# Prologue of the GNN kernel: the three-way bf16 split of the layer-0 queries moves from VectorE fill slots to a GpSimd loop, and the chunk normalisation loses its fills

A Trainium2 kernel in raw Bass, reviewed for correctness before it was run.

## The reference

~~~python
import numpy as np
import jax
import jax.numpy as jnp
def _softmax(x, axis=-1):
    return jax.nn.softmax(x, axis=axis)
def _gelu(x):
    return jax.nn.gelu(x, approximate=True)
def _silu(x):
    return jax.nn.silu(x)
def _sigmoid(x):
    return jax.nn.sigmoid(x)
def _layernorm(x, axis=-1, eps=1e-05):
    m = jnp.mean(x, axis=axis, keepdims=True)
    v = jnp.var(x, axis=axis, keepdims=True)
    return (x - m) / jnp.sqrt(v + eps)
def _scatter_add(tgt, idx, src, axis=0):
    return tgt.at[idx].add(src)
def _segment_sum(src, seg, n):
    return jax.ops.segment_sum(src, seg, n)
kernel_name = 'mk_gnn_preln_d1_gnn_r8_248974'
def setup_inputs(seed: int=0):
    np.random.seed(seed)
    _w = jnp.asarray
    def _rec_inputs():
        import jax
        import jax.numpy as jnp
        _gk = jax.random.key(seed)
        x = -0.0005121 + 1.001 * jax.random.normal(jax.random.fold_in(_gk, 1), (12500, 64), jnp.float32)
        src = jax.random.randint(jax.random.fold_in(_gk, 2), (200000,), 0, 12500, jnp.int32)
        dst = jax.random.randint(jax.random.fold_in(_gk, 3), (200000,), 0, 12500, jnp.int32)
        _o = jnp.argsort(dst, stable=True)
        src = src[_o]
        dst = dst[_o]
        edge_attr_64 = -9.77346e-05 + 0.999888 * jax.random.normal(jax.random.fold_in(_gk, 11), (200000, 64), jnp.float32)
        return (x, src, dst, edge_attr_64)
    x, src, dst, edge_attr_64 = _rec_inputs()
    def _L0_gnn_setup():
        import jax, jax.numpy as jnp
        import numpy as np
        N, E, D, H, L = (6250, 100000, 64, 4, 2)
        DH = D // H
        def layer_norm(h, g, b, eps=1e-05):
            mu = h.mean(-1, keepdims=True)
            var = ((h - mu) ** 2).mean(-1, keepdims=True)
            return (h - mu) / jnp.sqrt(var + eps) * g + b
        def exphormer_layer(h, edge_attr, src, dst, p):
            wq, wk, we, wv, wo, bo, g1, be1, w1, b1, w2, b2, g2, be2 = p
            n = h.shape[0]
            Qh = (h @ wq).reshape(n, H, DH)
            Kh = (h @ wk).reshape(n, H, DH)
            Vh = (h @ wv).reshape(n, H, DH)
            Eh = (edge_attr @ we).reshape(-1, H, DH)
            s = jnp.sum(Kh[src] * Qh[dst] * Eh, axis=-1, keepdims=True) / np.sqrt(DH)
            score = jnp.exp(jnp.clip(s, -5.0, 5.0))
            msg = Vh[src] * score
            wV = jax.ops.segment_sum(msg, dst, num_segments=n)
            Z = jax.ops.segment_sum(score, dst, num_segments=n)
            h_attn = (wV / (Z + 1e-06)).reshape(n, D)
            h1 = layer_norm(h + (h_attn @ wo + bo), g1, be1)
            ffn = jax.nn.relu(h1 @ w1 + b1) @ w2 + b2
            return layer_norm(h1 + ffn, g2, be2)
        key = jax.random.key(seed)
        ks = jax.random.split(key, 16)
        s = 1.0 / np.sqrt(D)
        inp = {'x': jax.random.normal(ks[0], (N, D), jnp.float32), 'edge_attr': jax.random.normal(ks[1], (E, D), jnp.float32), 'edge_index': jax.random.randint(ks[2], (2, E), 0, N, jnp.int64), 'WQ': jax.random.normal(ks[3], (L, D, D), jnp.float32) * s, 'WK': jax.random.normal(ks[4], (L, D, D), jnp.float32) * s, 'WE': jax.random.normal(ks[5], (L, D, D), jnp.float32) * s, 'WV': jax.random.normal(ks[6], (L, D, D), jnp.float32) * s, 'WO': jax.random.normal(ks[7], (L, D, D), jnp.float32) * s, 'bO': jnp.zeros((L, D), jnp.float32), 'ln1_g': jnp.ones((L, D), jnp.float32), 'ln1_b': jnp.zeros((L, D), jnp.float32), 'W1': jax.random.normal(ks[8], (L, D, 2 * D), jnp.float32) * s, 'b1': jnp.zeros((L, 2 * D), jnp.float32), 'W2': jax.random.normal(ks[9], (L, 2 * D, D), jnp.float32) * (1.0 / np.sqrt(2 * D)), 'b2': jnp.zeros((L, D), jnp.float32), 'ln2_g': jnp.ones((L, D), jnp.float32), 'ln2_b': jnp.zeros((L, D), jnp.float32)}
        return inp
    _L0_gnn_all = _L0_gnn_setup()
    _L0_gnn_in = {k: v for k, v in _L0_gnn_all.items() if k in ('WQ', 'WK', 'WE', 'WV', 'WO', 'bO', 'ln1_g', 'ln1_b', 'W1', 'b1', 'W2', 'b2', 'ln2_g', 'ln2_b')}
    del _L0_gnn_all
    return {'x': x, 'src': src, 'dst': dst, 'edge_attr_64': edge_attr_64, 'L0_gnn_WQ': _L0_gnn_in['WQ'], 'L0_gnn_WK': _L0_gnn_in['WK'], 'L0_gnn_WE': _L0_gnn_in['WE'], 'L0_gnn_WV': _L0_gnn_in['WV'], 'L0_gnn_WO': _L0_gnn_in['WO'], 'L0_gnn_bO': _L0_gnn_in['bO'], 'L0_gnn_ln1_g': _L0_gnn_in['ln1_g'], 'L0_gnn_ln1_b': _L0_gnn_in['ln1_b'], 'L0_gnn_W1': _L0_gnn_in['W1'], 'L0_gnn_b1': _L0_gnn_in['b1'], 'L0_gnn_W2': _L0_gnn_in['W2'], 'L0_gnn_b2': _L0_gnn_in['b2'], 'L0_gnn_ln2_g': _L0_gnn_in['ln2_g'], 'L0_gnn_ln2_b': _L0_gnn_in['ln2_b']}
def reference(x, src, dst, edge_attr_64, L0_gnn_WQ, L0_gnn_WK, L0_gnn_WE, L0_gnn_WV, L0_gnn_WO, L0_gnn_bO, L0_gnn_ln1_g, L0_gnn_ln1_b, L0_gnn_W1, L0_gnn_b1, L0_gnn_W2, L0_gnn_b2, L0_gnn_ln2_g, L0_gnn_ln2_b):
    import jax
    import jax.numpy as jnp
    def _L0_gnn_ref(x, edge_attr, edge_index, WQ, WK, WE, WV, WO, bO, ln1_g, ln1_b, W1, b1, W2, b2, ln2_g, ln2_b):
        import jax, jax.numpy as jnp
        import numpy as np
        N, E, D, H, L = (6250, 100000, 64, 4, 2)
        DH = D // H
        def layer_norm(h, g, b, eps=1e-05):
            mu = h.mean(-1, keepdims=True)
            var = ((h - mu) ** 2).mean(-1, keepdims=True)
            return (h - mu) / jnp.sqrt(var + eps) * g + b
        def exphormer_layer(h, edge_attr, src, dst, p):
            wq, wk, we, wv, wo, bo, g1, be1, w1, b1, w2, b2, g2, be2 = p
            n = h.shape[0]
            Qh = (h @ wq).reshape(n, H, DH)
            Kh = (h @ wk).reshape(n, H, DH)
            Vh = (h @ wv).reshape(n, H, DH)
            Eh = (edge_attr @ we).reshape(-1, H, DH)
            s = jnp.sum(Kh[src] * Qh[dst] * Eh, axis=-1, keepdims=True) / np.sqrt(DH)
            score = jnp.exp(jnp.clip(s, -5.0, 5.0))
            msg = Vh[src] * score
            wV = jax.ops.segment_sum(msg, dst, num_segments=n)
            Z = jax.ops.segment_sum(score, dst, num_segments=n)
            h_attn = (wV / (Z + 1e-06)).reshape(n, D)
            h1 = layer_norm(h + (h_attn @ wo + bo), g1, be1)
            ffn = jax.nn.relu(h1 @ w1 + b1) @ w2 + b2
            return layer_norm(h1 + ffn, g2, be2)
        src = edge_index[0]
        dst = edge_index[1]
        h = x
        for l in range(L):
            p = (WQ[l], WK[l], WE[l], WV[l], WO[l], bO[l], ln1_g[l], ln1_b[l], W1[l], b1[l], W2[l], b2[l], ln2_g[l], ln2_b[l])
            h = exphormer_layer(h, edge_attr, src, dst, p)
        return h
    edge_index = jnp.stack([src, dst])
    h = jnp.maximum(_layernorm(x, axis=-1), 0.0)
    x = x + _L0_gnn_ref(h, edge_attr_64, edge_index, L0_gnn_WQ, L0_gnn_WK, L0_gnn_WE, L0_gnn_WV, L0_gnn_WO, L0_gnn_bO, L0_gnn_ln1_g, L0_gnn_ln1_b, L0_gnn_W1, L0_gnn_b1, L0_gnn_W2, L0_gnn_b2, L0_gnn_ln2_g, L0_gnn_ln2_b)
    return x
_drawn_inputs = setup_inputs
def setup_inputs(seed=0):
    import zlib
    import numpy as np
    out = dict(_drawn_inputs(seed))
    spreads = {'L0_gnn_bO': (0.0, 0.1),
     'L0_gnn_ln1_g': (1.0, 0.2),
     'L0_gnn_ln1_b': (0.0, 0.1),
     'L0_gnn_b1': (0.0, 0.1),
     'L0_gnn_b2': (0.0, 0.1),
     'L0_gnn_ln2_g': (1.0, 0.2),
     'L0_gnn_ln2_b': (0.0, 0.1)}
    factors = {}
    for name, (base, spread) in spreads.items():
        noise = np.random.default_rng([zlib.crc32(name.encode()), seed]).standard_normal(out[name].shape)
        drawn = base * np.exp(spread * noise) if base else spread * noise
        out[name] = jnp.asarray(drawn.astype(out[name].dtype))
    for name, factor in factors.items():
        out[name] = (out[name] * factor).astype(out[name].dtype)
    return out
~~~

## The kernel before

This version passed the check below.

Parts that the change does not touch are left out, as marked.

~~~python
from contextlib import ExitStack
import numpy as np
import concourse.bass as bass
from concourse import mybir
F32 = mybir.dt.float32
BF16 = mybir.dt.bfloat16
I32 = mybir.dt.int32
ALU = mybir.AluOpType
ACT = mybir.ActivationFunctionType
X = mybir.AxisListType.X
P = 128
N, E, D, H, L = 12500, 200000, 64, 4, 2
DH = D // H
HID = 2 * D
EPS = 1e-5
TILES = 8
RING = 4
PAIR = 2
GE = TILES * P
ITERS = -(-E // (RING * GE))
GROUPS = ITERS * RING
EDGE_TILES = GROUPS * TILES
EP = GROUPS * GE
WINDOWS = PAIR * ITERS
ITEMS = ITERS - 1
LAST = ITEMS - 1
QUAD = 2 * PAIR
CH = 14
CHUNKS = WINDOWS // CH
HALVES = ((0, 8), (8, 6))
assert WINDOWS % CH == 0
NP_ = WINDOWS * P
assert NP_ >= N and GROUPS % 2 == 0
LAG = 2
WIN = 80
Q_ROWS = NP_ + P
DUMP = NP_ + P
S_ROWS = NP_ + 2 * P
SW = D + H
CREDIT = 4
NEWTON = 3
RSQRT_MAGIC = float(0x5F3759DF)
GATHER_PASSES = 6
assert (ITERS - 1) % GATHER_PASSES == 0
LAST_TILES = -(-E // P) - (GROUPS - 1) * TILES
assert 0 < LAST_TILES <= TILES
IDX_AHEAD = RING
def done(n):
    return n + (CREDIT + 1)
def gnn(nc, x, src, dst, base, edge_attr_t, wkvq, we, wo, bo, g1, be1, w1, b1, w2, b2, g2, be2, out):
    ctx = ExitStack()
    with ctx:
        def sb(name, shape, dt=F32):
            return ctx.enter_context(nc.sbuf_tensor(name, shape, dt))
        def bank(name, shape, dt=F32):
            return ctx.enter_context(nc.psum_tensor(name, shape, dt))
        def sem(name):
            return ctx.enter_context(nc.semaphore(name))
        kv_table = [nc.dram_tensor(f"kv_table{l}", (NP_, 2 * D), F32).ap() for l in range(L)]
        q_table = [nc.dram_tensor(f"q_table{l}", (Q_ROWS, 3 * D), BF16).ap() for l in range(L)]
        sums = [nc.dram_tensor(f"sums{l}", (S_ROWS, SW), F32).ap() for l in range(L)]
# ... lines 62 to 243 left out
        pool_passed = sem("pool_passed")
        pe_passed = sem("pe_passed")
        g_indexed = sem("g_indexed")
        g_attr_loaded = sem("g_attr_loaded")
        g_gathered = [sem(f"g_gathered{l}") for l in range(L)]
        g_step = sem("g_step")
        g_projected = sem("g_projected")
        g_clipped = sem("g_clipped")
        g_scored = sem("g_scored")
        g_msg_ready = sem("g_msg_ready")
        g_summed = sem("g_summed")
        g_sum_ready = sem("g_sum_ready")
        g_added = [sem(f"g_added{l}") for l in range(L)]
        ZERO_FILLS = 4
        DIVIDE_STEPS = 2
        RSQRT_STEPS = 4 + 3 * NEWTON
        NORM_STEPS = 1 + 4 + RSQRT_STEPS + 3 + 1
        SPLIT_STEPS = 3
        CHUNK_STEPS = 3 + RSQRT_STEPS
        G_STEPS = 11
        block = ctx.enter_context(nc.Block())
        def window_rows(table, first, w):
            return table[bass.ds(first * P, w * P), :].rearrange("(w p) c -> p w c", p=P)
        @block.sync
        def _(sp):
            sp.dma_start(x_all[:, 0:CH], x[:, 0:CH]).then_inc(x_loaded[0], 16)
            sp.wait_ge(pool_consts, 2)
            for half in range(2):
                sp.dma_start(wkvq_sb[half * D:(half + 1) * D, :, half * 3 * D:(half + 1) * 3 * D],
                             wkvq.rearrange("l k n -> k l n")).then_inc(kvq_weights_loaded, 16)
            sp.dma_start(x_all[:, CH:WINDOWS], x[:, CH:WINDOWS]).then_inc(x_loaded[1], 16)
            sp.dma_start(src_all[:], src).then_inc(indices_loaded, 16)
            sp.dma_start(dst_all[:], dst).then_inc(indices_loaded, 16)
            sp.dma_start(base_all[:], base.partition_broadcast(P)).then_inc(indices_loaded, 16)
            for half in range(2):
                on = slice(half * D, (half + 1) * D)
                sp.dma_start(we_sb[on, :, on], we.rearrange("l k n -> k l n")).then_inc(weights_loaded, 16)
            sp.dma_start(wo_sb[0:D], wo.rearrange("l k n -> k l n")).then_inc(weights_loaded, 16)
            sp.dma_start(wo_sb[D:D + 1], bo.unsqueeze(0)).then_inc(weights_loaded, 16)
            sp.dma_start(w1_sb[:], w1.rearrange("l k n -> k l n")).then_inc(weights_loaded, 16)
            sp.dma_start(b1_sb[:], b1).then_inc(weights_loaded, 16)
            sp.dma_start(w2_sb[:], w2.rearrange("l k n -> k l n")).then_inc(weights_loaded, 16)
# ... lines 286 to 293 left out
            with sp.Fori(0, CHUNKS) as c:
                for half, (w0, w) in enumerate(HALVES):
                    sp.wait_ge(c_kvq_ready, done(c * (CH // 2) + (w0 + w) // 2 - 1))
                    sp.dma_start(window_rows(kv_table[0], c * CH + w0, w), c_kvq[:, w0:w0 + w, 0:2 * D])\
                        .then_inc(c_kv_stored[half], 16)
                for half, (w0, w) in enumerate(HALVES):
                    sp.wait_ge(c_split_ready, done(2 * c + half))
                    sp.dma_start(window_rows(q_table[0], c * CH + w0, w), c_split[:, w0:w0 + w])\
                        .then_inc(c_q_stored[half], 16)
            def zero_sums(l):
                part = S_ROWS // ZERO_FILLS
# ... lines 305 to 322 left out
            def wait_q_table(l):
                if l == 0:
                    for stored in c_q_stored:
                        sp.wait_ge(stored, 16 * (CHUNKS + 1))
                else:
                    sp.wait_ge(q_stored, 16 * (l * ITEMS + 1))
# ... lines 329 to 352 left out
                            sp.wait_ge(g_projected, l * EDGE_TILES + 4 * q + (t + 1))
                            sp.sem_inc(sp_passed, 1)
                    sp.wait_ge(g_added[l], 16 * EDGE_TILES)
                    with sp.Fori(0, LAST) as j:
                        load_nsum(l, j, None)
                    load_nsum(l, LAST, None, QUAD)
        @block.gpsimd
        def _(pool):
            nc.gpsimd.memset(wkvq_sb[:], 0.0).then_inc(pool_consts, 1)
            nc.gpsimd.memset(we_sb[:], 0.0).then_inc(pool_consts, 1)
            nc.gpsimd.memset(zeros[:], 0.0).then_inc(pool_consts, 1)
            nc.gpsimd.memset(ones[:], 1.0).then_inc(pool_consts, 1)
            nc.gpsimd.memset(carry[:], 0.0).then_inc(pool_consts, 1)
            nc.gpsimd.memset(attn_t[:], 1.0).then_inc(pool_consts, 1)
            nc.gpsimd.iota(iota_i[:], [[1, P]], base=0, channel_multiplier=0).then_inc(pool_consts, 1)
            nc.gpsimd.iota(part_i[:], [[0, 1]], base=0, channel_multiplier=1).then_inc(pool_consts, 1)
            nc.gpsimd.iota(limit_i[:], [[PAIR * P, ITERS - LAG]], base=PAIR * P, channel_multiplier=0)\
                .then_inc(pool_consts, 1)
            def wait_kv_table(l):
                if l == 0:
                    for stored in c_kv_stored:
                        pool.wait_ge(stored, 16 * (CHUNKS + 1))
                else:
                    pool.wait_ge(kv_stored, 16 * (l * ITEMS + 1))
            pool.wait_ge(flag_ready, 1)
            bad = pool.value_load(flag[0:1, 0:1], min_val=0, max_val=P)
            with pool.If(bad < 1):
                for l in range(L):
                    wait_kv_table(l)
                    def gather_group(n, s, tiles=TILES):
                        pool.wait_ge(src_staged, done(n))
                        pool.wait_ge(msg_ready, done(n - RING))
                        pool.sem_inc(pool_passed, 1)
                        for t in range(tiles):
                            nc.gpsimd.indirect_dma_start(
                                out=kv[:, s, t, :], out_offset=None, in_=kv_table[l][:, :],
                                in_offset=bass.IndirectOffsetOnAxis(ap=src_slot[:, s, t:t + 1], axis=0),
# ... lines 390 to 396 left out
            with pool.Else():
                for l in range(L):
                    wait_kv_table(l)
                    if l == 0:
                        for stored in c_q_stored:
                            pool.wait_ge(stored, 16 * (CHUNKS + 1))
                    else:
                        pool.wait_ge(q_stored, 16 * (l * ITEMS + 1))
                    pool.wait_ge(q_pad_zeroed, 16 * L)
                    pool.wait_ge(sums_zeroed[l], 16 * ZERO_FILLS)
                    with pool.Fori(0, EDGE_TILES) as t:
                        n = l * EDGE_TILES + t
                        pool.wait_ge(g_indexed, n + 1)
                        pool.sem_inc(pool_passed, 1)
                        nc.gpsimd.indirect_dma_start(
                            out=g_kv[:], out_offset=None, in_=kv_table[l][:, :],
                            in_offset=bass.IndirectOffsetOnAxis(ap=g_src[:, 0:1], axis=0)).then_inc(g_gathered[l], 16)
                        nc.gpsimd.indirect_dma_start(
                            out=g_q3[:], out_offset=None, in_=q_table[l][:, :],
                            in_offset=bass.IndirectOffsetOnAxis(ap=g_dst[:, 0:1], axis=0)).then_inc(g_gathered[l], 16)
                        pool.wait_ge(g_sum_ready, n + 1)
                        pool.sem_inc(pool_passed, 1)
                        nc.gpsimd.indirect_dma_start(
                            out=sums[l][:, :], out_offset=bass.IndirectOffsetOnAxis(ap=g_to[:, 0:1], axis=0),
                            in_=g_sum[:], in_offset=None, compute_op=ALU.add).then_inc(g_added[l], 16)
                        pool.wait_ge(g_added[l], 16 * (t + 1))
                        pool.sem_inc(pool_passed, 1)
        @block.tensor
        def _(pe):
# ... lines 426 to 429 left out
            def turn_attn(m, w):
                pe.wait_ge(attn_ready, done(m))
                pe.sem_inc(pe_passed, 1)
                for k in range(w):
                    last = pe.transpose(nt_bank[0:D, k * P:(k + 1) * P], attn[:, k, :], ident[:])
                last.then_inc(attn_turned, 1)
            def project_attn(l, m, b, w):
                if l + 1 < L:
                    pe.wait_ge(kvq_staged, done(b))
                pe.wait_ge(attn_t_ready, done(m))
                for k in range(w):
                    last = pe.matmul(no_bank[:, k * D:(k + 1) * D], attn_t[:, k * P:(k + 1) * P], wo_sb[:, l, :],
                                     start=True, stop=True)
                last.then_inc(attn_projected, 1)
            def turn_h1(m, w):
                pe.wait_ge(h1_ready, done(m))
                pe.sem_inc(pe_passed, 1)
                for k in range(w):
                    last = pe.transpose(nt_bank[0:D, k * P:(k + 1) * P], h1[:, k, :], ident[:])
                last.then_inc(h1_turned, 1)
            def project_hidden(l, m, w):
                pe.wait_ge(h1_t_ready, done(m))
                pe.matmul(hid_bank[:, 0:w * P], w1_sb[:, l, :], h1_t[:, 0:w * P], start=True, stop=True).then_inc(hid_ready, 1)
            def project_ffn(l, m, w):
                pe.wait_ge(relu_ready, done(m))
                for k in range(w):
                    last = pe.matmul(ffn_of(w)[:, k * D:(k + 1) * D], hid[:, k * P:(k + 1) * P], w2_sb[:, l, :],
                                     start=True, stop=True)
                last.then_inc(ffn_ready, 1)
            def turn_h2(m, w):
                pe.wait_ge(h2_ready, done(m))
                pe.sem_inc(pe_passed, 1)
                for k in range(w):
                    last = pe.transpose(nt_bank[0:D, k * P:(k + 1) * P], h2[:, k, :], ident[:])
                last.then_inc(h2_turned, 1)
            def project_kvq(l, m, a, w):
                pe.wait_ge(h2_t_ready, done(m))
                pe.wait_ge(attn_used, done(a))
                pe.wait_ge(kvq_staged, done(m - 1))
                for k in range(w):
                    o = (no_bank, hid_bank)[k // PAIR][:, (k % PAIR) * 3 * D:(k % PAIR + 1) * 3 * D]
                    last = pe.matmul(o, h2_t[:, k * P:(k + 1) * P], wkvq_sb[0:D, l + 1, 0:3 * D], start=True, stop=True)
                last.then_inc(kvq_projected, 1)
            def turn_onehot(s, n):
                pe.wait_ge(onehot_built, done(n))
                pe.wait_ge(onehot_t_ready, done(n - 1))
                for t in range(TILES):
                    last = pe.transpose(t_bank[:, t, :], onehot[:, s % RING, t, :], ident_b[:])
                last.then_inc(onehot_turned, 1)
            def project_edges(l, i, s, n):
                pe.wait_ge(attr_loaded[s], 16 * (l * ITERS + i + 1))
                pe.wait_ge(key_used, done(n - 1))
                for t in range(TILES // 2):
                    last = pe.matmul(e_bank[:, t::TILES // 2, :], attr[:, s, t * P:(t + 1) * P], we_sb[:, l, :],
                                     start=True, stop=True)
                last.then_inc(edge_projected, 1)
            def spread_query(l, i, s, n):
                pe.wait_ge(onehot_t_ready, done(n))
                pe.wait_ge(q_win_loaded[s % 2], 16 * (2 * (l * ITERS + i) + s // 2 + 1))
                pe.wait_ge(query_used, done(n - 1))
                for t in range(TILES):
                    for k in range(3):
                        last = pe.matmul(q_bank[:, t, :], onehot_t[:, s % 2, t, :], q_win[:, s % 2, k * D:(k + 1) * D],
                                         start=(k == 0), stop=(k == 2))
                last.then_inc(query_spread, 1)
            def sum_group(s, n):
                pe.wait_ge(carry_onehot_built, done(n))
# ... lines 497 to 499 left out
                for t in range(TILES):
                    for k in range(3):
                        last = pe.matmul(acc, onehot[:, s % RING, t, :], msg3[:, s % 2, k, t, :],
                                         start=False, stop=(t == TILES - 1 and k == 2))
                last.then_inc(group_summed, 1)
            pe.wait_ge(dve_consts, 4)
            with pe.Fori(0, CHUNKS) as c:
                pe.wait_ge(c_h_ready, done(c))
                pe.sem_inc(pe_passed, 1)
                for half, (w0, w) in enumerate(HALVES):
                    for k in range(w // 2):
                        last = pe.transpose((nt_bank, acc_bank)[half][:, k * P:(k + 1) * P],
                                            c_h[:, w0 + 2 * k:w0 + 2 * k + 2, :].rearrange("p w d -> p (w d)"), ident[:])
                    last.then_inc(c_turned, 1)
                pe.wait_ge(kvq_weights_loaded, 32)
                for half, (w0, w) in enumerate(HALVES):
                    pe.wait_ge(c_h_t_ready, done(2 * c + half))
                    for k in range(w0 // 2, (w0 + w) // 2):
                        pe.wait_ge(c_kvq_ready, done(c * (CH // 2) + k - 3))
                        pe.matmul(kvq_banks[k % 4][:, 0:6 * D], c_h_t[:, k * P:(k + 1) * P], wkvq_sb[:, 0, :],
                                  start=True, stop=True).then_inc(c_projected, 1)
            pe.wait_ge(weights_loaded, 16 * 12)
            pe.wait_ge(bad_ready, 1)
            pe.matmul(nt_bank[0:1, 0:1], chk[:, 7:8], ones[:, 0:1], start=True, stop=True).then_inc(bad_summed, 1)
            pe.wait_ge(flag_ready, 1)
            bad = pe.value_load(flag[0:1, 0:1], min_val=0, max_val=P)
            with pe.If(bad < 1):
                turn_onehot(0, 0)
                for l in range(L):
                    def one_pass(i, edges=True, first=True, second=True, start=False, last_pass=False,
                                 w=PAIR):
                        m = l * ITEMS + i - LAG
# ... lines 532 to 591 left out
        def _(act):
# ... lines 593 to 610 left out
            def store_kv(l, j, m, w):
# ... lines 612 to 614 left out
                for k in range(w // PAIR):
                    last = nc.scalar.copy(kvq[:, k * PAIR:(k + 1) * PAIR, :].rearrange("p w c -> p (w c)"),
                                          (no_bank, hid_bank)[k][:, 0:PAIR * 3 * D])
                last.then_inc(kvq_staged, 1)
                act.wait_ge(kvq_staged, done(m))
                act.dma_start(window_rows(kv_table[l + 1], j * PAIR, w), kvq[:, 0:w, 0:2 * D]).then_inc(kv_stored, 16)
            def store_q(l, j, m, w):
                act.wait_ge(q_split_ready, done(m))
                act.dma_start(window_rows(q_table[l + 1], j * PAIR, w), q_split[:, 0:w]).then_inc(q_stored, 16)
            def store_out(j, m, w):
                act.wait_ge(h2_ready, done(m))
# ... lines 626 to 636 left out
            def msg_mid(s, n):
                act.wait_ge(msg_rest_ready, done(n))
                nc.scalar.copy(msg3[:, s % 2, 1], msg_rest[:]).then_inc(msg_mid_ready, 1)
            def write_sums(l, g, s, n, first_write=False):
                act.wait_ge(group_summed, done(n))
                nc.scalar.copy(carry[:, s % 2, :], acc).then_inc(carry_ready, 1)
# ... lines 643 to 648 left out
            def square(c):
                act.wait_ge(c_centered, done(c))
                nc.scalar.square(c_sq[:], c_cen[:]).then_inc(c_squared, 1)
            def keep_h(c):
                act.wait_ge(c_h_ready, done(c))
                nc.scalar.copy(h_all[:, bass.ds(c * CH, CH), :], c_h[:]).then_inc(c_h_kept, 1)
            def copy_half_t(c, half):
                w0, w = HALVES[half]
                act.wait_ge(c_turned, done(2 * c + half))
                nc.scalar.copy(c_h_t[:, w0 // 2 * P:(w0 + w) // 2 * P], (nt_bank, acc_bank)[half][:, 0:w // 2 * P])\
                    .then_inc(c_h_t_ready, 1)
            def stage_chunk(c):
                for half, (w0, w) in enumerate(HALVES):
                    act.wait_ge(c_split_ready, done(2 * (c - 1) + half))
                    act.wait_ge(c_kv_stored[half], 16 * (c + 1))
                    for k in range(w0 // 2, (w0 + w) // 2):
                        act.wait_ge(c_projected, done(c * (CH // 2) + k))
                        nc.scalar.copy(c_kvq[:, 2 * k:2 * k + 2, :].rearrange("p w c -> p (w c)"),
                                       kvq_banks[k % 4][:, 0:6 * D]).then_inc(c_kvq_ready, 1)
            for stored in c_kv_stored:
                act.sem_inc(stored, 16)
# ... lines 670 to 684 left out
            with act.If(bad < 1):
                copy_onehot_t(0, 0)
                for l in range(L):
                    def one_pass(i, edges=True, first=True, second=True, third=True, start=False, w=PAIR):
                        m = l * ITEMS + i - LAG
                        b, q = m - 1, m - 2
# ... lines 691 to 755 left out
        def _(dve):
# ... lines 757 to 770 left out
            v.tensor_copy(iota_ps, iota_f[:, 0:WIN]).then_inc(dve_consts, 1)
            v.tensor_scalar(ident[:], iota_f[:], part_f[:, 0:1], None, ALU.is_equal).then_inc(dve_consts, 1)
            v.tensor_scalar(ident_b[:], iota_f[:], part_f[:, 0:1], None, ALU.is_equal).then_inc(dve_consts, 1)
            v.tensor_scalar(below[:], iota_f[:], part_f[:, 0:1], None, ALU.is_lt).then_inc(dve_consts, 1)
            v.tensor_scalar(dump_f[:], part_f[:], float(DUMP), None, ALU.add).then_inc(chk_step, 1)
            def rsqrt_step(k, y, ssq, half, bits):
                if k == 0:
                    return v.tensor_scalar(ssq, ssq, 1.0 / D, EPS, ALU.mult, ALU.add)
                if k == 1:
                    return v.tensor_scalar(bits, ssq.bitcast(I32), 1, None, ALU.logical_shift_right)
                if k == 2:
                    return v.tensor_scalar(y.bitcast(I32), bits, -1.0, RSQRT_MAGIC, ALU.mult, ALU.add)
                if k == 3:
                    return v.tensor_scalar(half, ssq, -0.5, None, ALU.mult)
                if (k - 4) % 3 == 0:
                    return v.tensor_tensor(ssq, y, y, ALU.mult)
                if (k - 4) % 3 == 1:
                    return v.tensor_tensor(ssq, ssq, half, ALU.mult)
                return v.scalar_tensor_tensor(y, ssq, 1.5, y, ALU.add, ALU.mult)
            def norm_chunk(c, fill):
                xc = x_all[:, bass.ds(c * CH, CH), :]
                def step(k, ins):
                    ins.then_inc(c_step, 1)
                    fill(k)
                    dve.wait_ge(c_step, c * CHUNK_STEPS + (k + CREDIT + 1))
                step(0, v.tensor_reduce(c_tot[:], xc, X, ALU.add))
                v.scalar_tensor_tensor(c_cen[:], spread(c_tot[:], CH), -1.0 / D, xc, ALU.mult, ALU.add)\
                    .then_inc(c_centered, 1)
                fill(1)
                dve.sem_inc(c_step, 1)
                dve.wait_ge(c_squared, done(c))
                step(2, v.tensor_reduce(c_ssq[:], c_sq[:], X, ALU.add))
                for k in range(RSQRT_STEPS):
                    step(3 + k, rsqrt_step(k, c_rstd[:], c_ssq[:], c_half[:], c_bits[:]))
                dve.wait_ge(c_turned, done(2 * c - 1))
                dve.wait_ge(c_h_kept, done(c - 1))
                v.scalar_tensor_tensor(c_h[:], c_cen[:], 0.0, spread(c_rstd[:], CH), ALU.max, ALU.mult)\
                    .then_inc(c_h_ready, 1)
            def split_step_of(k, q, rest, split, step, count, last):
                if k > 0:
                    dve.wait_ge(step, count * SPLIT_STEPS + (k + CREDIT))
                if k == 0:
                    v.tensor_copy(split[:, :, 0:D], q).then_inc(step, 1)
                elif k == 1:
                    v.tensor_tensor(rest, q, split[:, :, 0:D], ALU.subtract).then_inc(step, 1)
                elif k == 2:
                    v.tensor_copy(split[:, :, D:2 * D], rest).then_inc(step, 1)
                else:
                    v.tensor_tensor(split[:, :, 2 * D:3 * D], rest, split[:, :, D:2 * D], ALU.subtract)\
                        .then_inc(last, 1)
            def split_half(c, half, steps=range(SPLIT_STEPS + 1)):
                w0, w = HALVES[half]
                for k in steps:
                    if k == 0:
                        dve.wait_ge(c_kvq_ready, done(c * (CH // 2) + (w0 + w) // 2 - 1))
                        dve.wait_ge(c_q_stored[half], 16 * (c + 1))
                    split_step_of(k, c_kvq[:, w0:w0 + w, 2 * D:3 * D], c_rest[:, w0:w0 + w], c_split[:, w0:w0 + w],
                                  c_split_step, 2 * c + half, c_split_ready)
            def norm_and_split(c, second_half):
                def fill(k):
                    if second_half and k in SECOND_AT:
                        split_half(c - 2, 1, [SECOND_AT.index(k)])
                    if k in FIRST_AT:
                        split_half(c - 1, 0, [FIRST_AT.index(k)])
                norm_chunk(c, fill)
            SECOND_AT = (0, 1, 2, 3)
            FIRST_AT = (8, 10, 12, 14)
            dve.wait_ge(x_loaded[0], 16)
            norm_chunk(0, lambda k: None)
            dve.wait_ge(x_loaded[1], 16)
            norm_and_split(1, second_half=False)
            with dve.Fori(2, CHUNKS) as c:
                norm_and_split(c, second_half=True)
            split_half(CHUNKS - 2, 1)
            cs = [3]
            def chk_link(ins):
                cs[0] += 1
                ins.then_inc(chk_step, 1)
                dve.wait_ge(chk_step, cs[0])
            dve.wait_ge(indices_loaded, 48)
            chk_link(v.tensor_copy(base_f[:], base_all[:]))
            chk_link(v.tensor_copy(limit_f[:], limit_i[:]))
            dve.wait_ge(dst_f_ready, 1)
            chk_link(v.tensor_tensor(rel[:, 0:GROUPS, :], dst_f[:].rearrange("p (g t) -> p g t", t=TILES),
                                     base_f[:].unsqueeze(2).to_broadcast([P, GROUPS, TILES]), ALU.subtract))
            chk_link(v.tensor_tensor(step_f[:, 1:GROUPS], base_f[:, 1:GROUPS], base_f[:, 0:GROUPS - 1], ALU.subtract))
            chk_link(v.memset(carry_rel[:, 0:1], -1.0))
            chk_link(v.tensor_scalar(carry_rel[:, 1:GROUPS], step_f[:, 1:GROUPS], part_f[:, 0:1], -1.0,
                                     ALU.subtract, ALU.mult))
            chk_link(v.tensor_copy(carry_rel[:, GROUPS:GROUPS + 1], carry_rel[:, 0:1]))
            chk_link(v.tensor_copy(rel[:, GROUPS:GROUPS + 2, :], rel[:, 0:2, :]))
            chk_link(v.tensor_reduce(chk[:, 0:1], rel[:, 0:GROUPS, :], mybir.AxisListType.XY, ALU.min))
            chk_link(v.tensor_reduce(chk[:, 3:4], rel[:, 0:GROUPS, :], mybir.AxisListType.XY, ALU.max))
            chk_link(v.tensor_reduce(chk[:, 1:2], step_f[:, 1:GROUPS], X, ALU.min))
            chk_link(v.tensor_tensor(limit_f[:], base_f[:, 6:6 + 4 * (ITERS - LAG - 1) + 1:4], limit_f[:], ALU.subtract))
            chk_link(v.tensor_reduce(chk[:, 2:3], limit_f[:], X, ALU.min))
            chk_link(v.tensor_scalar(chk[:, 3:4], chk[:, 3:4], -1.0, float(WIN - 1), ALU.mult, ALU.add))
            chk_link(v.tensor_reduce(chk[:, 6:7], chk[:, 0:4], X, ALU.min))
            v.tensor_scalar(chk[:, 7:8], chk[:, 6:7], 0.0, None, ALU.is_lt).then_inc(bad_ready, 1)
            dve.wait_ge(bad_summed, 1)
            v.tensor_copy(flag[:], nt_bank[0:1, 0:1]).then_inc(flag_ready, 1)
            split_half(CHUNKS - 1, 0)
            split_half(CHUNKS - 1, 1)
            dve.wait_ge(weights_loaded, 16 * 12)
            def norm_step(k, step, m, w, g, b, last):
                dve.wait_ge(step, m * NORM_STEPS + (k + CREDIT))
                y, c = res[:, 0:w], cen[:, 0:w]
                if k == 1:
                    ins = v.tensor_reduce(tot[:, 0:w], y, X, ALU.add)
                elif k == 2:
                    ins = v.scalar_tensor_tensor(c, spread(tot[:, 0:w], w), -1.0 / D, y, ALU.mult, ALU.add)
                elif k == 3:
                    ins = v.tensor_tensor(sq[:, 0:w], c, c, ALU.mult)
                elif k == 4:
                    ins = v.tensor_reduce(ssq[:, 0:w], sq[:, 0:w], X, ALU.add)
                elif k < 5 + RSQRT_STEPS:
                    ins = rsqrt_step(k - 5, rstd[:, 0:w], ssq[:, 0:w], half[:, 0:w], bits[:, 0:w])
                elif k == 5 + RSQRT_STEPS:
                    ins = v.tensor_tensor(c, c, spread(rstd[:, 0:w], w), ALU.mult)
                elif k == 6 + RSQRT_STEPS:
                    ins = v.tensor_tensor(c, c, g.unsqueeze(1).to_broadcast([P, w, D]), ALU.mult)
                else:
                    ins = v.tensor_tensor(last, c, b.unsqueeze(1).to_broadcast([P, w, D]), ALU.add)
                return ins.then_inc(step, 1)
            def divide_sums(m, w):
                dve.wait_ge(nsum_loaded, 16 * (m + 1))
                v.tensor_scalar(zrec[:, 0:w], nsum[:, 0:w, D:SW], 1e-6, None, ALU.add).then_inc(divide_step, 1)
                dve.wait_ge(divide_step, done(DIVIDE_STEPS * m))
                v.reciprocal(zrec[:, 0:w], zrec[:, 0:w]).then_inc(divide_step, 1)
                dve.wait_ge(divide_step, done(DIVIDE_STEPS * m + 1))
                v.tensor_tensor(attn[:, 0:w].rearrange("p w (h d) -> p w h d", h=H),
                                nsum[:, 0:w, 0:D].rearrange("p w (h d) -> p w h d", h=H),
                                zrec[:, 0:w].unsqueeze(3).to_broadcast([P, w, H, DH]), ALU.mult).then_inc(attn_ready, 1)
            def first_norm(l, j, m, w, steps):
                for k in steps:
                    if k == 0:
                        dve.wait_ge(attn_projected, done(m))
                        v.tensor_tensor(res[:, 0:w], no_bank[:, 0:w * D].rearrange("p (w d) -> p w d", w=w),
                                        h_all[:, bass.ds(j * PAIR, w), :], ALU.add).then_inc(attn_used, 1)
                        dve.wait_ge(attn_used, done(m))
                        dve.sem_inc(norm1_step, 1)
                    elif k < NORM_STEPS - 1:
                        norm_step(k, norm1_step, m, w, norm_sb[:, l, 0, :], norm_sb[:, l, 1, :], h1[:, 0:w])
                    else:
                        dve.wait_ge(norm1_step, m * NORM_STEPS + (k + CREDIT))
                        dve.sem_inc(h1_ready, 1)
                        v.tensor_tensor(h1_b[:, 0:w], h1[:, 0:w], b2_sb[:, l, :].unsqueeze(1).to_broadcast([P, w, D]),
                                        ALU.add).then_inc(norm1_step, 1)
            def second_norm(l, j, m, w, steps):
                xw = x_all[:, bass.ds(j * PAIR, w), :]
                for k in steps:
                    if k == 0:
                        dve.wait_ge(ffn_ready, done(m))
                        dve.wait_ge(norm1_step, (m + 1) * NORM_STEPS + CREDIT)
                        v.tensor_tensor(res[:, 0:w], ffn_of(w).rearrange("p (w d) -> p w d", w=w), h1_b[:, 0:w], ALU.add)\
                            .then_inc(norm2_step, 1)
                    elif k < NORM_STEPS - 1:
                        norm_step(k, norm2_step, m, w, norm_sb[:, l, 2, :], norm_sb[:, l, 3, :],
                                  h2[:, 0:w] if l + 1 < L else sq[:, 0:w])
                    else:
                        dve.wait_ge(norm2_step, m * NORM_STEPS + (k + CREDIT))
                        if l + 1 < L:
                            dve.sem_inc(h2_ready, 1)
                            v.tensor_scalar(h_all[:, bass.ds(j * PAIR, w), :], h2[:, 0:w], 1.0, None, ALU.mult)\
                                .then_inc(norm2_step, 1)
                        else:
                            v.tensor_tensor(xw, sq[:, 0:w], xw, ALU.add).then_inc(norm2_step, 1)
                            dve.wait_ge(norm2_step, m * NORM_STEPS + (k + CREDIT + 1))
                            dve.sem_inc(h2_ready, 1)
            def split_q(m, w, steps=range(SPLIT_STEPS + 1)):
                for k in steps:
                    if k == 0:
                        dve.wait_ge(kvq_staged, done(m))
                        dve.wait_ge(q_stored, 16 * (m + 1))
                    split_step_of(k, kvq[:, 0:w, 2 * D:3 * D], q_rest[:, 0:w], q_split[:, 0:w], split_step, m,
                                  q_split_ready)
            def stage_src(g, s):
                v.tensor_copy(src_slot[:, s % RING, :], src_all[:, bass.ds(g * TILES, TILES)]).then_inc(src_staged, 1)
            def build_onehot(g, s, n):
                dve.wait_ge(group_summed, done(n - RING))
                v.tensor_tensor(onehot[:, s % RING], iota_ps.unsqueeze(1).to_broadcast([P, TILES, WIN]),
                                rel[:, bass.ds(g, 1), :].rearrange("p a t -> p (a t)").unsqueeze(2)
                                .to_broadcast([P, TILES, WIN]), ALU.is_equal).then_inc(onehot_built, 1)
            def build_carry_onehot(g, s):
                v.tensor_scalar(carry_onehot[:, s % RING, :], iota_ps[0:WIN], carry_rel[0:WIN, bass.ds(g, 1)], None,
                                ALU.is_equal).then_inc(carry_onehot_built, 1)
            def use_keys(l, i, s, n, last_pass):
                lacking = (TILES - LAST_TILES) * (l + int(last_pass)) if s == RING - 1 else 0
                dve.wait_ge(kv_gathered[s], 16 * (TILES * (l * ITERS + i + 1) - lacking))
                dve.wait_ge(edge_projected, done(n))
                v.tensor_tensor(prod[:], kv[:, s, :, 0:D], e_bank[:], ALU.mult).then_inc(key_used, 1)
            def use_queries(n):
                dve.wait_ge(query_spread, done(n))
# ... lines 964 to 979 left out
            def msg_rest_of(s, n):
                dve.wait_ge(msg_hi_ready, done(n))
                v.tensor_tensor(msg_rest[:], msg[:], msg3[:, s % 2, 0], ALU.subtract).then_inc(msg_rest_ready, 1)
            def msg_lo(s, n):
                dve.wait_ge(msg_mid_ready, done(n))
                v.tensor_tensor(msg3[:, s % 2, 2], msg_rest[:], msg3[:, s % 2, 1], ALU.subtract)\
                    .then_inc(msg_lo_ready, 1)
            SPLIT_BY = {0: (0, 0, 0, 1, 2, 3, 4, 4)}
            SECOND_NORM_BY = {1: (0, 0, 0, 1, 2, 4, 6, 10), 2: (11, 13, 14, 16, 18, 20, 22, 22)}
            FIRST_NORM_BY = {2: (0, 0, 0, 0, 0, 0, 0, 4), 3: (5, 7, 9, 11, 13, 15, 17, 22)}
# ... lines 990 to 995 left out
            with dve.If(bad < 1):
# ... lines 997 to 1001 left out
                for l in range(L):
                    def one_pass(i, edges=True, first=True, second=True, third=True, start=False, last_pass=False,
                                 w=PAIR):
                        m = l * ITEMS + i - LAG
# ... lines 1006 to 1062 left out
            with dve.Else():
                for l in range(L):
                    with dve.Fori(0, EDGE_TILES) as t:
                        n = l * EDGE_TILES + t
                        def step(k, ins):
                            ins.then_inc(g_step, 1)
                            dve.wait_ge(g_step, n * G_STEPS + (k + 1))
# ... lines 1070 to 1109 left out
_WEIGHTS = ("WE", "WO", "bO", "ln1_g", "ln1_b", "W1", "b1", "W2", "b2", "ln2_g", "ln2_b")
def kernel(**inputs):
# ... lines 1112 to 1137 left out
    for name, a in arrays.items():
        a = np.ascontiguousarray(a)
        maps[f"in_{name}"] = a
        aps[name] = nc.dram_tensor(f"in_{name}", a.shape, mybir.dt.from_np(a.dtype), kind="ExternalInput").ap()
    aps["out"] = nc.dram_tensor("out_nodes", (P, WINDOWS, D), F32, kind="ExternalOutput").ap()
# ... lines 1143 to 1147 left out
~~~

## The change

In the prologue, VectorE normalised each chunk of node windows and also split the staged queries into three bf16 parts, mostly inside the gaps of the normalisation chain. The change gives the split of chunks 0 to 5 to the otherwise idle GpSimd, in a loop that follows ACT's staging, while VectorE runs only the normalisation. The last chunk's two halves stay on VectorE after the flag is published. The split helpers move to block level and take the engine as an argument, and `CHUNK_STEPS` drops the placeholder step that existed only for the fills.

~~~diff
--- before.py
+++ after.py
@@ -258,13 +258,31 @@
         DIVIDE_STEPS = 2
         RSQRT_STEPS = 4 + 3 * NEWTON
         NORM_STEPS = 1 + 4 + RSQRT_STEPS + 3 + 1
         SPLIT_STEPS = 3
-        CHUNK_STEPS = 3 + RSQRT_STEPS
+        CHUNK_STEPS = 2 + RSQRT_STEPS
         G_STEPS = 11
         block = ctx.enter_context(nc.Block())
         def window_rows(table, first, w):
             return table[bass.ds(first * P, w * P), :].rearrange("(w p) c -> p w c", p=P)
+        def split_step_of(ops, engine, k, q, rest, split, step, count, last):
+            if k > 0:
+                engine.wait_ge(step, count * SPLIT_STEPS + (k + CREDIT))
+            if k == 0:
+                ops.tensor_copy(split[:, :, 0:D], q).then_inc(step, 1)
+            elif k == 1:
+                ops.tensor_tensor(rest, q, split[:, :, 0:D], ALU.subtract).then_inc(step, 1)
+            elif k == 2:
+                ops.tensor_copy(split[:, :, D:2 * D], rest).then_inc(step, 1)
+            else:
+                ops.tensor_tensor(split[:, :, 2 * D:3 * D], rest, split[:, :, D:2 * D], ALU.subtract).then_inc(last, 1)
+        def split_half(ops, engine, c, half):
+            w0, w = HALVES[half]
+            engine.wait_ge(c_kvq_ready, done(c * (CH // 2) + (w0 + w) // 2 - 1))
+            engine.wait_ge(c_q_stored[half], 16 * (c + 1))
+            for k in range(SPLIT_STEPS + 1):
+                split_step_of(ops, engine, k, c_kvq[:, w0:w0 + w, 2 * D:3 * D], c_rest[:, w0:w0 + w],
+                              c_split[:, w0:w0 + w], c_split_step, 2 * c + half, c_split_ready)
         @block.sync
         def _(sp):
             sp.dma_start(x_all[:, 0:CH], x[:, 0:CH]).then_inc(x_loaded[0], 16)
             sp.wait_ge(pool_consts, 2)
@@ -367,8 +385,11 @@
             nc.gpsimd.iota(iota_i[:], [[1, P]], base=0, channel_multiplier=0).then_inc(pool_consts, 1)
             nc.gpsimd.iota(part_i[:], [[0, 1]], base=0, channel_multiplier=1).then_inc(pool_consts, 1)
             nc.gpsimd.iota(limit_i[:], [[PAIR * P, ITERS - LAG]], base=PAIR * P, channel_multiplier=0)\
                 .then_inc(pool_consts, 1)
+            with pool.Fori(0, CHUNKS - 1) as c:
+                for part in range(2):
+                    split_half(nc.gpsimd, pool, c, part)
             def wait_kv_table(l):
                 if l == 0:
                     for stored in c_kv_stored:
                         pool.wait_ge(stored, 16 * (CHUNKS + 1))
@@ -786,63 +807,29 @@
                     return v.tensor_tensor(ssq, y, y, ALU.mult)
                 if (k - 4) % 3 == 1:
                     return v.tensor_tensor(ssq, ssq, half, ALU.mult)
                 return v.scalar_tensor_tensor(y, ssq, 1.5, y, ALU.add, ALU.mult)
-            def norm_chunk(c, fill):
+            def norm_chunk(c):
                 xc = x_all[:, bass.ds(c * CH, CH), :]
                 def step(k, ins):
                     ins.then_inc(c_step, 1)
-                    fill(k)
                     dve.wait_ge(c_step, c * CHUNK_STEPS + (k + CREDIT + 1))
                 step(0, v.tensor_reduce(c_tot[:], xc, X, ALU.add))
                 v.scalar_tensor_tensor(c_cen[:], spread(c_tot[:], CH), -1.0 / D, xc, ALU.mult, ALU.add)\
                     .then_inc(c_centered, 1)
-                fill(1)
-                dve.sem_inc(c_step, 1)
                 dve.wait_ge(c_squared, done(c))
-                step(2, v.tensor_reduce(c_ssq[:], c_sq[:], X, ALU.add))
+                step(1, v.tensor_reduce(c_ssq[:], c_sq[:], X, ALU.add))
                 for k in range(RSQRT_STEPS):
-                    step(3 + k, rsqrt_step(k, c_rstd[:], c_ssq[:], c_half[:], c_bits[:]))
+                    step(2 + k, rsqrt_step(k, c_rstd[:], c_ssq[:], c_half[:], c_bits[:]))
                 dve.wait_ge(c_turned, done(2 * c - 1))
                 dve.wait_ge(c_h_kept, done(c - 1))
                 v.scalar_tensor_tensor(c_h[:], c_cen[:], 0.0, spread(c_rstd[:], CH), ALU.max, ALU.mult)\
                     .then_inc(c_h_ready, 1)
-            def split_step_of(k, q, rest, split, step, count, last):
-                if k > 0:
-                    dve.wait_ge(step, count * SPLIT_STEPS + (k + CREDIT))
-                if k == 0:
-                    v.tensor_copy(split[:, :, 0:D], q).then_inc(step, 1)
-                elif k == 1:
-                    v.tensor_tensor(rest, q, split[:, :, 0:D], ALU.subtract).then_inc(step, 1)
-                elif k == 2:
-                    v.tensor_copy(split[:, :, D:2 * D], rest).then_inc(step, 1)
-                else:
-                    v.tensor_tensor(split[:, :, 2 * D:3 * D], rest, split[:, :, D:2 * D], ALU.subtract)\
-                        .then_inc(last, 1)
-            def split_half(c, half, steps=range(SPLIT_STEPS + 1)):
-                w0, w = HALVES[half]
-                for k in steps:
-                    if k == 0:
-                        dve.wait_ge(c_kvq_ready, done(c * (CH // 2) + (w0 + w) // 2 - 1))
-                        dve.wait_ge(c_q_stored[half], 16 * (c + 1))
-                    split_step_of(k, c_kvq[:, w0:w0 + w, 2 * D:3 * D], c_rest[:, w0:w0 + w], c_split[:, w0:w0 + w],
-                                  c_split_step, 2 * c + half, c_split_ready)
-            def norm_and_split(c, second_half):
-                def fill(k):
-                    if second_half and k in SECOND_AT:
-                        split_half(c - 2, 1, [SECOND_AT.index(k)])
-                    if k in FIRST_AT:
-                        split_half(c - 1, 0, [FIRST_AT.index(k)])
-                norm_chunk(c, fill)
-            SECOND_AT = (0, 1, 2, 3)
-            FIRST_AT = (8, 10, 12, 14)
             dve.wait_ge(x_loaded[0], 16)
-            norm_chunk(0, lambda k: None)
+            norm_chunk(0)
             dve.wait_ge(x_loaded[1], 16)
-            norm_and_split(1, second_half=False)
-            with dve.Fori(2, CHUNKS) as c:
-                norm_and_split(c, second_half=True)
-            split_half(CHUNKS - 2, 1)
+            with dve.Fori(1, CHUNKS) as c:
+                norm_chunk(c)
             cs = [3]
             def chk_link(ins):
                 cs[0] += 1
                 ins.then_inc(chk_step, 1)
@@ -868,10 +855,10 @@
             chk_link(v.tensor_reduce(chk[:, 6:7], chk[:, 0:4], X, ALU.min))
             v.tensor_scalar(chk[:, 7:8], chk[:, 6:7], 0.0, None, ALU.is_lt).then_inc(bad_ready, 1)
             dve.wait_ge(bad_summed, 1)
             v.tensor_copy(flag[:], nt_bank[0:1, 0:1]).then_inc(flag_ready, 1)
-            split_half(CHUNKS - 1, 0)
-            split_half(CHUNKS - 1, 1)
+            for part in range(2):
+                split_half(v, dve, CHUNKS - 1, part)
             dve.wait_ge(weights_loaded, 16 * 12)
             def norm_step(k, step, m, w, g, b, last):
                 dve.wait_ge(step, m * NORM_STEPS + (k + CREDIT))
                 y, c = res[:, 0:w], cen[:, 0:w]
@@ -941,9 +928,9 @@
                 for k in steps:
                     if k == 0:
                         dve.wait_ge(kvq_staged, done(m))
                         dve.wait_ge(q_stored, 16 * (m + 1))
-                    split_step_of(k, kvq[:, 0:w, 2 * D:3 * D], q_rest[:, 0:w], q_split[:, 0:w], split_step, m,
+                    split_step_of(v, dve, k, kvq[:, 0:w, 2 * D:3 * D], q_rest[:, 0:w], q_split[:, 0:w], split_step, m,
                                   q_split_ready)
             def stage_src(g, s):
                 v.tensor_copy(src_slot[:, s % RING, :], src_all[:, bass.ds(g * TILES, TILES)]).then_inc(src_staged, 1)
             def build_onehot(g, s, n):
~~~

## The check

The check is the build for the chip, then a run in the instruction-level simulator with its race detector on. The run must end, and the outputs must be finite and agree with the reference within bounds. The ways it can end:

A. it passes
B. a data race: two accesses to the same memory (SBUF, PSUM or DRAM) that nothing orders, a PSUM bank conflict among them
C. a semaphore race: a wait that different increments can meet, or an increment or clear that is not ordered with a wait and can change what the wait sees
D. deadlock or hang: instructions wait on each other for ever, whether the build finds the cycle, the simulator stops, or the run times out
E. NaN or inf turns up in an output or on the way
F. wrong values: finite, but they differ from the reference by more than the check allows
G. a read of memory that was never written or still holds another tile's data, or an access out of bounds
H. the build refuses the kernel: no space, an operand or instruction that the hardware rules do not allow, or a check of the builder such as low-precision accumulation
I. the chip stops the program with an error

## The review, before the run

Sizes: `ITERS` = 49, `WINDOWS` = 98, `CHUNKS` = 7. The halves are 8 and 6 windows, and `CREDIT` = 4.

**Normalisation counts.** `c_step` now receives step 0, step 1 and thirteen rsqrt steps, which is 15 per chunk. `CHUNK_STEPS = 2 + RSQRT_STEPS` is also 15. The wait `c * CHUNK_STEPS + (k + CREDIT + 1)` matches every k. `c_cen` is still ordered by `c_centered` and `c_squared`, and `c_h` by `c_turned` and `c_h_kept`. Safe.

**Split chain inside GpSimd.** Half number `count = 2c + half` starts with `c_split_step` at 4 + 3·count. The waits for k = 1, 2, 3 ask for one, two and three more, so each read-after-write is covered. Safe as long as only GpSimd increments.

**Data buffers.**
- `c_kvq`: ACT overwrites it after `c_split_ready` and `c_kv_stored`. The last reader of q is k = 1, which completes before k = 3 increments. Safe.
- `c_split` and `c_rest`: reuse waits on `c_q_stored[half]` ≥ 16·(c+1), which follows the store, which follows the split. This also covers the change of engine for each half's data, as long as only the split of that half can meet SP's `c_split_ready` wait. Safe on that condition.

**Hardware rules.** All operands of the moved instructions are staging tensors that are also read or written by DMA, so none is in PSUM and GpSimd may touch them. Copy and subtract are ordinary GpSimd operations, and the split arithmetic is unchanged.

**Deadlock.** Staging chunk c needs the split of c−1. That needs the staging of c−1 and the store of c−2. The chain only goes backwards, and GpSimd reaches the `flag_ready` wait after its loop. Safe.

**Credits.** The initial increments are not visible. If VectorE gives them, they precede its `c_h`, hence ACT's staging and GpSimd's first increment. Safe.

**Handover from GpSimd to VectorE: least trust.** `c_split_step` and `c_split_ready` now have two producers: GpSimd for counts 0–11 and VectorE for counts 12 and 13. Before, `split_half(CHUNKS - 2, 1)` preceded the last chunk on the same engine. Now VectorE enters count 12 after only two waits of its own:
- `c_kvq_ready` ≥ done(45), which is ACT's fourth copy of chunk 6. For half 0 ACT waits only for `c_split_ready` done(10).
- `c_q_stored[0]` ≥ 112, the half-0 store of chunk 5, which likewise needs only count 10.

Neither requires count 11, the second half of chunk 5, which GpSimd may still be running.

The `bad_summed` path does not add it. PE's last projection waits for `c_kvq_ready` done(42 + 6 − 3) = done(45), still the first half. ACT's half-1 staging of chunk 6 and SP's half-1 store of chunk 5 wait for done(11), and nothing visible makes VectorE wait for either before count 12.

After count 10, `c_split_step` is 37. GpSimd's copy of count 11 should raise it to 38, and its k = 1 waits for 38. VectorE's first copy of count 12 adds one to the same semaphore and can meet that wait early. The subtraction could then read `c_split` before the copy has landed.

`c_split_ready` has the same flaw. SP and ACT wait for done(11) = 16, and the value after count 10 is 15. VectorE's k = 3 waits for 43 = 40 + 3, so GpSimd's three steps must be done, but not its closing subtraction. VectorE's increment could release SP's store and ACT's overwrite.

Elapsed time favours GpSimd, since VectorE runs the long `chk_link` chain first, but time is not an order. The one possible rescue is hidden: if ACT signals `dst_f_ready` after `stage_chunk(CHUNKS - 1)`, then `dve.wait_ge(dst_f_ready, 1)` covers count 11. Publishing it earlier, so that the checks overlap staging, seems likelier.

Chances: A 0.29, B 0.06, C 0.55, D 0.03, E 0.01, F 0.02, G 0.01, H 0.02, I 0.01.

Forecast: C.

## The result

The version failed with a semaphore race.

~~~text
SemaphoreRace: DVE (I-7753) increments semaphore 134:c_split_step from 40 to 41 and is not ordered after Pool (I-918)'s wait for it >= 38, which can be met by Pool (I-910) (incremented it to 38) and also by this update: on hardware the wait may pass after either.
~~~

## The repair

A later version passed the same check. Against the failing version:

~~~diff
--- before.py
+++ after.py
@@ -258,36 +258,38 @@
         DIVIDE_STEPS = 2
         RSQRT_STEPS = 4 + 3 * NEWTON
         NORM_STEPS = 1 + 4 + RSQRT_STEPS + 3 + 1
         SPLIT_STEPS = 3
         CHUNK_STEPS = 2 + RSQRT_STEPS
         G_STEPS = 11
         block = ctx.enter_context(nc.Block())
         def window_rows(table, first, w):
             return table[bass.ds(first * P, w * P), :].rearrange("(w p) c -> p w c", p=P)
-        def split_step_of(ops, engine, k, q, rest, split, step, count, last):
+        def split_step_of(ops, engine, k, q, rest, split, step, count, last, engine_passed=None):
             if k > 0:
                 engine.wait_ge(step, count * SPLIT_STEPS + (k + CREDIT))
+            if engine_passed is not None and k % 2 == 0:
+                engine.sem_inc(engine_passed, 1)
             if k == 0:
                 ops.tensor_copy(split[:, :, 0:D], q).then_inc(step, 1)
             elif k == 1:
                 ops.tensor_tensor(rest, q, split[:, :, 0:D], ALU.subtract).then_inc(step, 1)
             elif k == 2:
                 ops.tensor_copy(split[:, :, D:2 * D], rest).then_inc(step, 1)
             else:
                 ops.tensor_tensor(split[:, :, 2 * D:3 * D], rest, split[:, :, D:2 * D], ALU.subtract).then_inc(last, 1)
-        def split_half(ops, engine, c, half):
+        def split_half(ops, engine, c, half, engine_passed=None):
             w0, w = HALVES[half]
             engine.wait_ge(c_kvq_ready, done(c * (CH // 2) + (w0 + w) // 2 - 1))
             engine.wait_ge(c_q_stored[half], 16 * (c + 1))
             for k in range(SPLIT_STEPS + 1):
                 split_step_of(ops, engine, k, c_kvq[:, w0:w0 + w, 2 * D:3 * D], c_rest[:, w0:w0 + w],
-                              c_split[:, w0:w0 + w], c_split_step, 2 * c + half, c_split_ready)
+                              c_split[:, w0:w0 + w], c_split_step, 2 * c + half, c_split_ready, engine_passed)
         @block.sync
         def _(sp):
             sp.dma_start(x_all[:, 0:CH], x[:, 0:CH]).then_inc(x_loaded[0], 16)
             sp.wait_ge(pool_consts, 2)
             for half in range(2):
                 sp.dma_start(wkvq_sb[half * D:(half + 1) * D, :, half * 3 * D:(half + 1) * 3 * D],
                              wkvq.rearrange("l k n -> k l n")).then_inc(kvq_weights_loaded, 16)
             sp.dma_start(x_all[:, CH:WINDOWS], x[:, CH:WINDOWS]).then_inc(x_loaded[1], 16)
             sp.dma_start(src_all[:], src).then_inc(indices_loaded, 16)
@@ -382,19 +384,19 @@
             nc.gpsimd.memset(ones[:], 1.0).then_inc(pool_consts, 1)
             nc.gpsimd.memset(carry[:], 0.0).then_inc(pool_consts, 1)
             nc.gpsimd.memset(attn_t[:], 1.0).then_inc(pool_consts, 1)
             nc.gpsimd.iota(iota_i[:], [[1, P]], base=0, channel_multiplier=0).then_inc(pool_consts, 1)
             nc.gpsimd.iota(part_i[:], [[0, 1]], base=0, channel_multiplier=1).then_inc(pool_consts, 1)
             nc.gpsimd.iota(limit_i[:], [[PAIR * P, ITERS - LAG]], base=PAIR * P, channel_multiplier=0)\
                 .then_inc(pool_consts, 1)
             with pool.Fori(0, CHUNKS - 1) as c:
                 for part in range(2):
-                    split_half(nc.gpsimd, pool, c, part)
+                    split_half(nc.gpsimd, pool, c, part, pool_passed)
             def wait_kv_table(l):
                 if l == 0:
                     for stored in c_kv_stored:
                         pool.wait_ge(stored, 16 * (CHUNKS + 1))
                 else:
                     pool.wait_ge(kv_stored, 16 * (l * ITEMS + 1))
             pool.wait_ge(flag_ready, 1)
             bad = pool.value_load(flag[0:1, 0:1], min_val=0, max_val=P)
             with pool.If(bad < 1):
@@ -850,18 +852,19 @@
             chk_link(v.tensor_reduce(chk[:, 3:4], rel[:, 0:GROUPS, :], mybir.AxisListType.XY, ALU.max))
             chk_link(v.tensor_reduce(chk[:, 1:2], step_f[:, 1:GROUPS], X, ALU.min))
             chk_link(v.tensor_tensor(limit_f[:], base_f[:, 6:6 + 4 * (ITERS - LAG - 1) + 1:4], limit_f[:], ALU.subtract))
             chk_link(v.tensor_reduce(chk[:, 2:3], limit_f[:], X, ALU.min))
             chk_link(v.tensor_scalar(chk[:, 3:4], chk[:, 3:4], -1.0, float(WIN - 1), ALU.mult, ALU.add))
             chk_link(v.tensor_reduce(chk[:, 6:7], chk[:, 0:4], X, ALU.min))
             v.tensor_scalar(chk[:, 7:8], chk[:, 6:7], 0.0, None, ALU.is_lt).then_inc(bad_ready, 1)
             dve.wait_ge(bad_summed, 1)
             v.tensor_copy(flag[:], nt_bank[0:1, 0:1]).then_inc(flag_ready, 1)
+            dve.wait_ge(c_split_ready, done(2 * (CHUNKS - 1) - 1))
             for part in range(2):
                 split_half(v, dve, CHUNKS - 1, part)
             dve.wait_ge(weights_loaded, 16 * 12)
             def norm_step(k, step, m, w, g, b, last):
                 dve.wait_ge(step, m * NORM_STEPS + (k + CREDIT))
                 y, c = res[:, 0:w], cen[:, 0:w]
                 if k == 1:
                     ins = v.tensor_reduce(tot[:, 0:w], y, X, ALU.add)
                 elif k == 2:
~~~

## Which parts matter

Each of these was run through the same check:

- only the part of the repair at lines 267 to 270 (from `def split_step_of(ops, engine, k, q, rest, split, step, count, last):`) of the failing version: failed with a semaphore race, as before
- only the part of the repair at lines 278 to 278 (from `def split_half(ops, engine, c, half):`) of the failing version: failed with a semaphore race, as before
- only the part of the repair at lines 859 to 859 (from `for part in range(2):`) of the failing version: passed the check

## Why

The change gives `c_split_step` and `c_split_ready` two incrementing engines without ordering the handover between them.

**Who counts what.** The half number is `2 * c + half`. The new loop `with pool.Fori(0, CHUNKS - 1) as c:` runs six trips, so GpSimd makes counts 0 to 11. VectorE makes counts 12 and 13 through `split_half(v, dve, CHUNKS - 1, part)`. The tool's numbers fit a starting value of 4 on `c_split_step`, and each half adds `SPLIT_STEPS` = 3.

**The arithmetic of the message.**
- After counts 0 to 10 the value is 4 + 33 = 37.
- GpSimd's last half is c = 5, part 1, count 11. Its first copy raises the value to 38. This is the increment named as Pool I-910.
- The k = 1 step waits for `count * SPLIT_STEPS + (k + CREDIT)` = 33 + 5 = 38. This is the wait named as Pool I-918.
- GpSimd's two further steps bring the value to 40. VectorE's first copy of count 12 then takes it from 40 to 41. This is DVE I-7753.

In the simulated run GpSimd's three counted steps of count 11 came first, which is why the tool saw 40 to 41. Nothing forced that order. Before count 12, VectorE waits in `split_half` for two things:
- `c_kvq_ready` ≥ done(45), ACT's first-half staging of chunk 6;
- `c_q_stored[0]` ≥ 112, the first-half store of chunk 5.

Both need only count 10. The earlier `bad_summed` wait goes through PE, whose last projection again asks `c_kvq_ready` only for done(45). VectorE's increment is therefore not ordered after GpSimd's wait, and on another schedule it could be the one that raises 37 to 38. Before the change both producers were VectorE, and program order settled the matter.

`c_split_ready` was open in the same way. VectorE's k = 3 wait for 43 needs GpSimd's three counted steps but not its closing subtraction. The tool reported only the first race, so this second one is a reading of the code.

**The repair.** The line that removes the fault is

`dve.wait_ge(c_split_ready, done(2 * (CHUNKS - 1) - 1))`

It waits for done(11) = 16. Count 11 is the twelfth half, and VectorE has split nothing yet, so only GpSimd's closing subtraction can bring the value there. That subtraction stands after GpSimd's waits for 38, 39 and 40. Every increment that VectorE's split steps make on either semaphore thus comes after all of GpSimd's waits on `c_split_step` and its increments of both. This is a real order, not a silenced report, and this line alone passed the check.

The `pool_passed` additions are not needed for this check, which passes without them. The two runs of their parts alone (267 to 270, and 278) failed as before. Each adds only parameters or a guard on `None`, so neither puts a `pool_passed` increment into GpSimd's loop. No run shows the complete `pool_passed` set without the VectorE wait. It would give VectorE nothing to wait on in the printed code, so it should still fail (not run).

**Not settled.** ACT's body is only partly printed, so where `dst_f_ready` is raised is unknown. The report shows only that it gives no usable order. Whether a run ever gave wrong values is not shown.

## On a chip

It could do harm, but only on a schedule where GpSimd lags behind VectorE's long check chain: an early VectorE increment of `c_split_ready` could let SP store count 11's `c_split` before its third part is written. The harm through `c_split_step` is less certain, because the GPSIMD page of the Trainium skill reports stale reads for partitions that a different core wrote, and this copy and subtraction cover the same partitions. This rests on the code and that page; no chip run is shown.

## The review in hindsight

The forecast was right, and so was the cause. The deciding step was to list what VectorE waits for before count 12 and reduce each wait to a half number: "Neither requires count 11, the second half of chunk 5, which GpSimd may still be running." It then followed the `bad_summed` path to done(45) and found that it adds nothing. The wait for 38 and the two producers are those the tool printed, and 37 is the value just before the Pool increment to 38 that it names.

One doubt was left to a hidden line: whether `dst_f_ready` comes after `stage_chunk(CHUNKS - 1)`. The printed text could not close it, and the review said so.

One step is less certain than the rest. "The subtraction could then read `c_split` before the copy has landed" takes as a hazard a read by GpSimd of partitions that the same core has just written. The GPSIMD page does not report that case as stale. The semaphore race does not depend on it, and the review's second case, the early release of SP's store through `c_split_ready`, crosses engines and carries the harm better.

## What to carry to other kernels

When part of a loop moves to another engine, list every semaphore that the moved and the remaining trips both increment. At the handover, check that the new producer waits for the old producer's last trip, not for the trip before it. A wait on the total is safe only if no other engine's increment can supply the count early. Waiting for the old producer's closing increment before the first new one was enough here, while the favourable order seen in the simulated run was not.
